# A change to a kernel

A Trainium2 kernel in raw Bass. Each change is traced through the code before it is run; then its result is given, and at the end why.

## The inputs

The reference program's inputs, by name, type and shape:

~~~text
x: float32 [4, 256, 256]
fside_BxSxS_0: float32 [4, 256, 256]
cond_512: float32 [4, 64]
L0_cond_w: float32 [256]
L0_cond_u: float32 [256]
L0_ffn_router: float32 [256, 8]
L0_ffn_w_up_gate: float32 [8, 256, 352]
L0_ffn_w_down: float32 [8, 176, 256]
L0_ffn_shared_w_up_gate: float32 [256, 1408]
L0_ffn_shared_w_down: float32 [704, 256]
L1_cond_w: float32 [256]
L1_cond_u: float32 [256]
L1_ffn_W_up: float32 [256, 256]
L1_ffn_W_down: float32 [256, 256]
L1_ffn_W_gate: float32 [8, 256]
L1_ffn_W_expert: float32 [256, 256]
~~~

## The kernel

This version passes the check below. Parts that the changes do not touch are left out, as marked.

~~~python
from contextlib import ExitStack
import concourse.bass as bass
from concourse import mybir
F32 = mybir.dt.float32
F32R = mybir.dt.float32r
BF16 = mybir.dt.bfloat16
U32 = mybir.dt.uint32
ALU = mybir.AluOpType
ACT = mybir.ActivationFunctionType
AX = mybir.AxisListType
P = 128
B, T, C = 4, 256, 256
CH = C // P
NT = B * T // P
TB = T // P
E, CAP = 8, 320
I, J = 176, 704
IA = 112
IB = I - IA
JC = J // P
JR = J - JC * P
SLOTS = E * CAP
EXP30 = 10686474581524.463
ROUNDS = ((0, 2), (2, 3), (3, 4))
NCHUNK = JC + 1
L1W = CH * (3 * C + E)
SPLIT = 1
TURN_AT = {1: 6, 2: 11, 3: 14}
ROUTE_AT = (7, 12, 14)
RANK_AT = (8, 13, 14)
STEPS0 = (5, 1, 1, 1, 0, 2, 3, 1, 1, 1, 1, 1, 1, 2, 0)
STEPS1 = (0, 0, 1, 1, 1, 1, 1, 1, 1, 2, 1, 2, 1, 2, 1, 2, 1, 2, 1, 1, 0)
WEIGHTS_AT = (9, 10)
CAP1_AT = (14, 15, 16, 17)
DOWN_BEHIND = (7, 13, 18)
TAKE_BEHIND = (14, 16)
def adaln_ffn(nc, x_cm, x_tm, k_cm, cond, wu, router, sup, sdn, mup, mdn, l1w, out):
    slots_in = nc.dram_tensor("slots_in", (SLOTS, C), F32).ap()
    slots_out = nc.dram_tensor("slots_out", (SLOTS, C), F32).ap()
    with ExitStack() as ctx:
        def sb(name, shape, dt=F32):
            return ctx.enter_context(nc.sbuf_tensor(name, shape, dt))
        def sem(name):
            return ctx.enter_context(nc.semaphore(name))
        def sems(name, n):
            return [sem(f"{name}{i}") for i in range(n)]
        k = sb("k", [P, B, CH, T])
        xc = sb("xc", [P, B, CH, T])
        xt = sb("xt", [P, NT, C])
        ek = sb("ek", [P, B, CH, T])
        ekv = sb("ekv", [P, B, CH, T])
        euk = sb("euk", [P, 2, B, CH, T])
        nf = sb("nf", [P, CH, T])
        nb = sb("nb", [P, CH, T + 1])
        df = sb("df", [P, CH, T])
        db = sb("db", [P, CH, T + 1])
        euv = sb("euv", [P, CH, T])
        htok = sb("htok", [P, NT, C])
        wu_s = sb("wu_s", [P, 4, CH])
        cond_s = sb("cond_s", [P, B, 64])
        zsum = sb("zsum", [P, B])
        gate_t = sb("gate_t", [P, 3, B])
        halfp = sb("halfp", [P, B])
        oscale = sb("oscale", [P, B])
        ew = sb("ew", [P, 2, 2, CH])
        decay = sb("decay", [P, 2, B, CH])
        turn = sb("turn", [P, CH, P + E])
        sup_s = sb("sup_s", [P, CH * 2 * J])
        sdn_s = sb("sdn_s", [P, NCHUNK, C])
        mup_s = sb("mup_s", [P, 2, 2, CH, 2 * I])
        mup_w = sb("mup_w", [P, 2, 2, CH, 2 * I], F32R)
        mdn_s = sb("mdn_s", [IA, E, 2, C])
        l1_w = sb("l1_w", [P, 2, L1W], F32R)
        ident = sb("ident", [P, P])
        before = sb("before", [P, P], BF16)
        ones = sb("ones", [P, P], BF16)
        iota_e = sb("iota_e", [P, E])
        gate_a = sb("gate_a", [P, 2, CAP])
        hid = sb("hid", [P, 2, NCHUNK, T])
        buf = sb("buf", [P, 2, 5, C])
        bufT = sb("bufT", [P, 2, 2, CH, 2 * CAP], F32R)
        hidm = sb("hidm", [IA, 2, 2, CAP])
        outb = sb("outb", [P, 2, 3, C])
        zero = outb[:].rearrange("p k r d -> p (k r d)")[:, 0:512]
        got = ek[:].rearrange("p b c t -> p (b c t)").rearrange("p (k n d) -> p k n d", k=2, n=TB * 2)
        got2 = ekv[:].rearrange("p b c t -> p (b c t)").rearrange("p (k n d) -> p k n d", k=2, n=TB * 2)
        h1 = hid[:, 0, 0:2 * CH].rearrange("p (k c) t -> p k c t", k=2)
        l1_s = htok[:].rearrange("p n d -> p (n d)")[:, 0:L1W]
        h1_w, hid1_w = (bufT[:].rearrange("p k q c s -> p (k q c s)")[:, i * 4 * CH * T:(i + 1) * 4 * CH * T]
                        .rearrange("p (k q c t) -> p k q c t", k=2, q=2, c=CH) for i in range(2))
        lg = sb("lg", [P, NT, E])
        top8 = sb("top8", [P, NT, 8])
        idx8 = sb("idx8", [P, NT, 8], U32)
        eidx = sb("eidx", [P, 2, NT])
        oh = sb("oh", [P, 2, NT, E])
        hot = sb("hot", [P, NT, E], BF16)
        ohp = sb("ohp", [P, 2, NT, E])
        pos = sb("pos", [P, 2, NT])
        posc = sb("posc", [P, 2, NT])
        over = sb("over", [P, 2, NT])
        slot = sb("slot", [P, 2, NT])
        valid = sb("valid", [P, 2, NT])
        put_at = sb("put_at", [P, 2, NT], U32)
        get_at = sb("get_at", [P, 2, NT], U32)
        dtop = sb("dtop", [P, NT])
        dth = sb("dth", [P, NT])
        cw = sb("cw", [P, 2, NT])
        top1 = sb("top1", [P, B, TB, 8])
        dtop1 = sb("dtop1", [P, B, TB])
        dth1 = sb("dth1", [P, B, TB])
        rw = sb("rw", [P, B, 3, TB])
        def bank(name):
            return ctx.enter_context(nc.psum_tensor(name, [P, 512], F32))
        hb = [bank(f"hb{i}") for i in range(4)]
        dn = [bank(f"dn{i}") for i in range(2)]
        tp = [bank(f"tp{i}") for i in range(2)]
        shared = [("shared", b, j) for b in range(B) for j in range(NCHUNK)]
        chunks = shared[:(B - 1) * NCHUNK + SPLIT]
        nearly = len(chunks)
        chunks += [("expert", e, j) for e in range(E) for j in range(2)]
        nlate = len(chunks)
        chunks += shared[nearly:]
        nchunks = len(chunks)
        chunk_banks, unit = [], 0
        for kind, _, j in chunks:
            n = 2 if kind == "expert" and j == 0 else 1
            chunk_banks.append([(unit + i) % 4 for i in range(n)])
            unit += n
        steps1 = [(b, i) for b in range(B) for i in range(7)]
        plan1 = []
        for c in range(nlate):
            n = STEPS1[c - ROUTE_AT[-1]] if c >= ROUTE_AT[-1] else 0
            plan1.append([steps1.pop(0) for _ in range(n)])
        plan1.append(steps1)
        exp_order = [(0, 0), (0, 1), (0, 2), (0, 3), (1, 0), (1, 1), (1, 2), (1, 3)]
        exp_count, n_exp = {}, 3
        for l, b in exp_order:
            n_exp += CH + (l == 0)
            exp_count[l, b] = n_exp
        EXP0 = [exp_count[0, b] for b in range(B)]
        EXP1 = [exp_count[1, b] for b in range(B)]
        def chunk_before(c):
            need = 0
            for b_ in chunk_banks[c]:
                last = max((i for i in range(c) if b_ in chunk_banks[i]), default=-1)
                need = max(need, last + 1)
            return need
        ld_k, ld_x = sems("ld_k", B), sems("ld_x", B)
        ld_small, ld_cond, ld_router = sem("ld_small"), sem("ld_cond"), sem("ld_router")
        ld_sup, ld_sdn, ld_xt = sems("ld_sup", 3), sem("ld_sdn"), sem("ld_xt")
        ld_mup, ld_mdn = sems("ld_mup", E // 2), sem("ld_mdn")
        mup_hi = sem("mup_hi")
        mup_ready = sem("mup_ready")
        ld_l1 = sem("ld_l1")
        consts = sem("consts")
        zeroed = sem("zeroed")
        ek_capped = sem("ek_capped")
        capped = sem("capped")
        prep = sem("prep")
        scan_ready = sem("scan_ready")
        exp_done = sem("exp_done")
        tanh_done = sem("tanh_done")
        vec = sem("vec")
        h0_ready = sem("h0_ready")
        htp_ready = sem("htp_ready")
        htok_ready = sem("htok_ready")
        lg_ready = sem("lg_ready")
        den_ready = sem("den_ready")
        hot_ready = sem("hot_ready")
        pos_ready = sem("pos_ready")
        dtop_ready = sem("dtop_ready")
        dth_ready = sem("dth_ready")
        put_ready = sem("put_ready")
        routed = sem("routed")
        up_ready = sem("up_ready")
        silu_ready = sem("silu_ready")
        hid_ready = sem("hid_ready")
        sh_ready = sem("sh_ready")
        sh_taken = sem("sh_taken")
        scattered = sem("scattered")
        ld_head = sems("ld_head", E // 2)
        ld_buf = sems("ld_buf", E // 2)
        btp_ready = sem("btp_ready")
        bufT_hi = sem("bufT_hi")
        bufT_ready = sem("bufT_ready")
        mo_ready = sem("mo_ready")
        mo_taken = sem("mo_taken")
        written = sems("written", 2)
        q1_ready = sem("q1_ready")
        gathered = sems("gathered", B)
        x1_ready = sem("x1_ready")
        x1T_ready = sem("x1T_ready")
        tanh1_done = sem("tanh1_done")
        l1_hi, l1_ready = sem("l1_hi"), sem("l1_ready")
        h1_gated = sem("h1_gated")
        h1_hi = sem("h1_hi")
        h1_ready = sem("h1_ready")
        up1_ready = sem("up1_ready")
# ... lines 199 to 210 left out
        def got_of(b, j, i):
            g = got if b < 2 else got2
            return g[:, j, (b % 2) * TB + i]
        def store_expert(sp, e):
            sp.wait_ge(mo_taken, 2 * (e + 1))
            rows = slots_out[e * CAP:(e + 1) * CAP]
            sp.dma_start(rows[0:2 * P].rearrange("(r p) d -> p r d", p=P), outb[:, e % 2, 0:2]).then_inc(written[e % 2], 16)
            sp.dma_start(rows[2 * P:CAP], outb[0:CAP - 2 * P, e % 2, 2]).then_inc(written[e % 2], 16)
        @block.sync
        def _(sp):
# ... lines 221 to 228 left out
            sp.dma_start(xc[:, 1], x_cm[:, 1]).then_inc(ld_x[1], 16)
            for i, (a, z) in enumerate(((0, 1024), (1024, 2048), (2048, 2 * CH * J))):
                sp.dma_start(sup_s[:, a:z], sup[:, a:z]).then_inc(ld_sup[i], 16)
            sp.dma_start(xc[:, 2], x_cm[:, 2]).then_inc(ld_x[2], 16)
            sp.dma_start(sdn_s[:, 0:JC], sdn[0:JC * P].rearrange("(j p) d -> p j d", p=P)).then_inc(ld_sdn, 16)
            sp.dma_start(sdn_s[0:JR, JC], sdn[JC * P:J]).then_inc(ld_sdn, 16)
            sp.dma_start(xc[:, 3], x_cm[:, 3]).then_inc(ld_x[3], 16)
            sp.dma_start(xt[:], x_tm).then_inc(ld_xt, 16)
            sp.wait_ge(consts, 1)
            for i in range(10):
                sp.dma_start(slots_in[i * 256:(i + 1) * 256].rearrange("(p r) d -> p (r d)", r=2),
                             zero).then_inc(zeroed, 16)
            def load_mup(q):
                if q >= 2:
                    sp.wait_ge(mup_ready, 2 * (q - 1))
                sp.dma_start(mup_s[:, q % 2], mup[:, 2 * q:2 * q + 2]).then_inc(ld_mup[q], 16)
            load_mup(0)
            sp.dma_start(mdn_s[:, :, 0], mdn[:, 0:IA].rearrange("e i d -> i e d")).then_inc(ld_mdn, 16)
            sp.dma_start(mdn_s[0:IB, :, 1], mdn[:, IA:I].rearrange("e i d -> i e d")).then_inc(ld_mdn, 16)
            load_mup(1)
            def load_pair(q):
                if q >= 2:
                    sp.wait_ge(btp_ready, 3 * (q - 1))
                rows = slots_in[q * 2 * CAP:(q + 1) * 2 * CAP].rearrange("(r p) d -> p r d", p=P)
                sp.dma_start(buf[:, q % 2, 0:2], rows[:, 0:2]).then_inc(ld_head[q], 16)
                sp.dma_start(buf[:, q % 2, 2:], rows[:, 2:]).then_inc(ld_buf[q], 16)
            sp.wait_ge(scattered, 16 * 2 * NT)
            load_pair(0)
            load_pair(1)
            sp.dma_start(l1_s, l1w).then_inc(ld_l1, 16)
            for q in range(E // 2):
                if q + 2 < E // 2:
                    load_pair(q + 2)
                    load_mup(q + 2)
                store_expert(sp, 2 * q)
                store_expert(sp, 2 * q + 1)
            for n in range(NT):
                sp.wait_ge(y_done, n + 1)
                sp.dma_start(out[n * P:(n + 1) * P], xt[:, n]).then_inc(stored, 16)
            sp.wait_ge(stored, 16 * NT)
        @block.gpsimd
        def _(pool):
            nc.gpsimd.memset(zero, 0.0).then_inc(consts, 1)
            nc.gpsimd.memset(ident[:], 0.0).then_inc(consts, 1)
            nc.gpsimd.memset(ones[:], 1.0).then_inc(consts, 1)
            for e in range(E):
                nc.gpsimd.memset(iota_e[:, e:e + 1], float(e)).then_inc(consts, 1)
            pool.wait_ge(consts, 3 + E)
            nc.gpsimd.affine_select(out=ident[:], in_=ident[:], compare_op=ALU.not_equal, fill=1.0, base=0,
                                    pattern=[[-1, P]], channel_multiplier=1).then_inc(consts, 1)
            for c in range(CH):
                eye = turn[:, c, c * E:c * E + P]
                nc.gpsimd.affine_select(out=eye, in_=zero[:, 0:P], compare_op=ALU.not_equal, fill=1.0, base=0,
                                        pattern=[[-1, P]], channel_multiplier=1).then_inc(consts, 1)
            nc.gpsimd.affine_select(out=before[:], in_=ones[:], compare_op=ALU.is_ge, fill=0.0, base=-1,
                                    pattern=[[1, P]], channel_multiplier=-1).then_inc(consts, 1)
            steps = [0]
            def made(ins):
                steps[0] += 1
                ins.then_inc(prep, 1)
                return steps[0]
            def add_den(l, b):
                pool.wait_ge(scan_ready, 8 * (l * B + b) + 4)
                made(nc.gpsimd.tensor_tensor(df[:], euk[:, l, b], df[:], ALU.add))
            def add_num(l, b):
                pool.wait_ge(scan_ready, 8 * (l * B + b) + 8)
                made(nc.gpsimd.tensor_tensor(nf[:], euv[:] if l == 0 else k[:, b], nf[:], ALU.add))
            for b in range(B):
                pool.wait_ge(ek_capped, b + 1)
                made(nc.gpsimd.tensor_tensor(ekv[:, b], ek[:, b], k[:, b], ALU.mult))
                if steps[0] > 1:
                    pool.wait_ge(prep, steps[0] - 1)
                pool.wait_ge(capped, b + 1)
                pool.wait_ge(prep, made(nc.gpsimd.tensor_tensor(euv[:], euk[:, 0, b], k[:, b], ALU.mult)))
                add_den(0, b)
                add_num(0, b)
            def split_mup(e):
                pool.wait_ge(mup_hi, e + 1)
                nc.gpsimd.tensor_tensor(mup_w[:, e % 2, 1], mup_s[:, (e // 2) % 2, e % 2], mup_w[:, e % 2, 0].bitcast(F32),
                                        ALU.subtract).then_inc(mup_ready, 1)
            pool.wait_ge(zeroed, 160)
            for r, (b0, b1) in enumerate(ROUNDS):
                if r == 1:
                    split_mup(0)
                    split_mup(1)
                pool.wait_ge(put_ready, r + 1)
                pool.wait_ge(htok_ready, b1 * TB)
                for n in range(b0 * TB, b1 * TB):
                    for j in range(2):
                        nc.gpsimd.indirect_dma_start(
                            out=slots_in, out_offset=bass.IndirectOffsetOnAxis(ap=put_at[:, j, n:n + 1], axis=0),
                            in_=htok[:, n], in_offset=None, bounds_check=SLOTS - 1, oob_is_err=False).then_inc(scattered, 16)
            def help1(c):
                for b, step in plan1[c]:
                    if step == 0:
                        pool.wait_ge(capped, B + b + 1)
                        pool.wait_ge(prep, made(nc.gpsimd.tensor_tensor(k[:, b], euk[:, 1, b], k[:, b], ALU.mult)))
                        add_den(1, b)
                    elif step == 1:
                        add_num(1, b)
            for c in range(nearly):
                help1(c)
            for e in range(E):
# ... lines 332 to 334 left out
                if e >= E - 2:
                    half = slice((e - E + 2) * L1W // 2, (e - E + 3) * L1W // 2)
                    pool.wait_ge(l1_hi, e - E + 3)
                    nc.gpsimd.tensor_tensor(l1_w[:, 1, half], l1_s[:, half], l1_w[:, 0, half].bitcast(F32), ALU.subtract).then_inc(l1_ready, 1)
                help1(nearly + 2 * e + 1)
            help1(nlate)
            pool.wait_ge(written[0], 32 * (E // 2))
            pool.wait_ge(written[1], 32 * (E // 2))
            pool.wait_ge(q1_ready, B)
            pool.wait_ge(routed, 1)
            for b in range(B):
                for i in range(TB):
                    for j in range(2):
                        nc.gpsimd.indirect_dma_start(
                            out=got_of(b, j, i), out_offset=None, in_=slots_out,
                            in_offset=bass.IndirectOffsetOnAxis(ap=get_at[:, j, b * TB + i:b * TB + i + 1], axis=0)).then_inc(gathered[b], 16)
            for b in range(1, B - 1):
                pool.wait_ge(h1_hi, CH * (b + 2))
                nc.gpsimd.tensor_tensor(h1_w[:, (b + 1) % 2, 1, 1], h1[:, (b + 1) % 2, 1], h1_w[:, (b + 1) % 2, 0, 1].bitcast(F32),
                                        ALU.subtract).then_inc(h1_ready, 1)
                for i in range(TB):
                    n = b * TB + i
                    pool.wait_ge(ex_taken, n + 1)
                    nc.gpsimd.tensor_tensor(xt[:, n], euv[:, i], xt[:, n], ALU.add).then_inc(ex_added, 1)
        @block.scalar
        def _(act):
# ... lines 361 to 366 left out
            def exps(l, b):
                if l == 0:
                    act.wait_ge(ld_k[b], 16)
                    nc.scalar.activation(ek[:, b], k[:, b], ACT.Exp).then_inc(exp_done, 1)
                for c in range(CH):
                    nc.scalar.activation(euk[:, l, b, c], k[:, b, c], ACT.Exp, bias=wu_s[:, 2 + l, c:c + 1]).then_inc(exp_done, 1)
            def tanh_x(b):
                act.wait_ge(ld_x[b], 16)
                nc.scalar.activation(xc[:, b], xc[:, b], ACT.Tanh, scale=0.5).then_inc(tanh_done, 1)
# ... lines 376 to 383 left out
            def turned(b):
                act.wait_ge(htp_ready, b + 1)
                for i in range(TB):
                    rows = tp[i][:, 0:2 * (P + E)].rearrange("p (c d) -> p c d", d=P + E)[:, :, 0:P]
                    nc.scalar.copy(htok[:, b * TB + i].rearrange("p (c d) -> p c d", d=P), rows).then_inc(htok_ready, 1)
                for i in range(TB):
                    nc.scalar.copy(lg[:, b * TB + i], tp[i][:, P:P + E]).then_inc(lg_ready, 1)
            def silu(c):
# ... lines 392 to 396 left out
                if kind == "shared":
                    if j < JC:
                        src, dst = bank0[:, 0:T], gate_a[:, c % 2, 0:T]
                    else:
                        src, dst = bank0[P - JR:P, 0:T], gate_a[0:JR, c % 2, 0:T]
                elif j == 0:
                    src, dst = bank0[0:IA, 0:CAP], gate_a[0:IA, c % 2]
                else:
                    src, dst = bank0[P - IB:P, 0:CAP], gate_a[0:IB, c % 2]
                nc.scalar.activation(dst, src, ACT.Silu).then_inc(silu_ready, 1)
            def take_bufT(t):
                q, i = divmod(t, 3)
                act.wait_ge(btp_ready, t + 1)
                n = min(2, 5 - 2 * i)
                dst = bufT[:, q % 2, 0, :, 2 * i * P:(2 * i + n) * P]
                src = tp[t % 2][:, 0:n * CH * P].rearrange("p (c s) -> p c s", c=CH)
                nc.scalar.copy(dst, src).then_inc(bufT_hi, 1)
            def high_mup(e):
                if e % 2 == 0:
                    act.wait_ge(ld_mup[e // 2], 16)
                if e >= 2:
                    act.wait_ge(up_ready, nearly + 2 * (e - 1))
                nc.scalar.copy(mup_w[:, e % 2, 0], mup_s[:, (e // 2) % 2, e % 2]).then_inc(mup_hi, 1)
            def take_out(e):
                if e >= 2:
                    act.wait_ge(written[e % 2], 32 * (e // 2))
                act.wait_ge(mo_ready, 2 * e + 1)
                nc.scalar.copy(outb[:, e % 2, 0:2], dn[0][:].rearrange("p (r d) -> p r d", r=2)).then_inc(mo_taken, 1)
                act.wait_ge(mo_ready, 2 * e + 2)
                nc.scalar.copy(outb[0:CAP - 2 * P, e % 2, 2], dn[1][0:CAP - 2 * P, 0:C]).then_inc(mo_taken, 1)
            turned(0)
            for c in range(nearly):
# ... lines 429 to 432 left out
                if c in WEIGHTS_AT:
                    high_mup(WEIGHTS_AT.index(c))
                for r, (b0, b1) in enumerate(ROUNDS):
                    if c == ROUTE_AT[r]:
                        act.wait_ge(dtop_ready, r + 1)
# ... lines 438 to 461 left out
            def tanh_x1(b):
                act.wait_ge(x1T_ready, b + 1)
                if b >= 2:
                    act.wait_ge(ex_ready, b - 1)
                nc.scalar.activation(h1[:, b % 2], tp[b % 2][:].rearrange("p (c t) -> p c t", c=CH), ACT.Tanh, scale=0.5).then_inc(tanh1_done, 1)
            def high_h1(b):
                for c in range(CH):
                    act.wait_ge(h1_gated, CH * b + c + 1)
                    nc.scalar.copy(h1_w[:, b % 2, 0, c], h1[:, b % 2, c]).then_inc(h1_hi, 1)
# ... lines 471 to 489 left out
        def _(v):
            ticks = [0]
            def tick(ins):
                ticks[0] += 1
                ins.then_inc(vec, 1)
                return ticks[0]
            def after(n):
                v.wait_ge(vec, n)
# ... lines 498 to 505 left out
            def decays(l, b):
                return tick(nc.vector.tensor_scalar(decay[:, l, b], ew[:, 1, l], halfp[:, b:b + 1], None, ALU.mult))
            after(decays(0, 0))
            def scans(src, fwd, bwd, dec, b):
                for c in range(CH):
                    d = dec[c].to_broadcast([P, T])
                    nc.vector.tensor_tensor_scan(fwd[:, c], d, src[:, b, c], 0.0, ALU.mult, ALU.add).then_inc(scan_ready, 1)
                    nc.vector.tensor_tensor_scan(rev(bwd[:, c, 0:T]), d, rev(src[:, b, c]), 0.0, ALU.mult, ALU.add).then_inc(scan_ready, 1)
            def both_ways(out, fwd, bwd, dec):
                for c in range(CH):
                    n = tick(nc.vector.scalar_tensor_tensor(out=out[:, c], in0=bwd[:, c, 1:T + 1], scalar=dec[c],
                                                            in1=fwd[:, c], op0=ALU.mult, op1=ALU.add))
                after(n)
            def cap_ek(b):
                v.wait_ge(exp_done, EXP0[b] - CH)
                nc.vector.tensor_scalar(ek[:, b], ek[:, b], EXP30, None, ALU.min).then_inc(ek_capped, 1)
            def cap_euk(l, b):
                v.wait_ge(exp_done, (EXP0, EXP1)[l][b])
                nc.vector.tensor_scalar(euk[:, l, b], euk[:, l, b], EXP30, None, ALU.min).then_inc(capped, 1)
            def wkv(l, b, step):
                eu = euk[:, l, b]
                dec = [decay[:, l, b, c:c + 1] for c in range(CH)]
                den, num = (df[:], nf[:]) if l == 0 else (ek[:, b], ekv[:, b])
                den_sum = 4 * b + 3 if l == 0 else 4 * B + 3 * b + 2
                if step == 0:
                    if l == 0 and b == 0:
# ... lines 532 to 540 left out
                    scans(ekv, nf, nb, dec, b)
                    if l == 0 and b + 1 < B:
                        cap_ek(b + 1)
                        cap_euk(0, b + 1)
                elif step == 2:
                    v.wait_ge(prep, den_sum)
                    both_ways(df, df, db, dec)
                    nc.vector.tensor_scalar(den, df[:], 1e-8, None, ALU.max).then_inc(den_ready, 1)
                elif step == 3:
                    v.wait_ge(prep, den_sum + 1)
                    both_ways(num, nf, nb, dec)
                elif step < 6:
                    v.wait_ge(den_ready, l * B + b + 1)
                    half = den[:, step - 4]
                    after(tick(nc.vector.reciprocal(half, half)))
                elif l == 0:
                    after(tick(nc.vector.scalar_tensor_tensor(out=nf[:], in0=nf[:], scalar=oscale[:, b:b + 1],
                                                              in1=df[:], op0=ALU.mult, op1=ALU.mult)))
                    v.wait_ge(tanh_done, b + 1)
                    nc.vector.scalar_tensor_tensor(out=xc[:, b], in0=xc[:, b], scalar=1.0, in1=nf[:],
                                                   op0=ALU.add, op1=ALU.mult).then_inc(h0_ready, 1)
                    v.wait_ge(h0_ready, b + 1)
                else:
                    nc.vector.scalar_tensor_tensor(out=eu, in0=num, scalar=oscale[:, b:b + 1],
                                                   in1=den, op0=ALU.mult, op1=ALU.mult).then_inc(q1_ready, 1)
                    v.wait_ge(q1_ready, b + 1)
            def hidden(c):
                v.wait_ge(silu_ready, c + 1)
                banks = [hb[i] for i in chunk_banks[c]]
                kind, b, j = chunks[c]
                if kind == "shared":
                    if b >= 2:
                        v.wait_ge(sh_ready, b - 1)
                    if j < JC:
                        up, g, dst = banks[0][:, T:2 * T], gate_a[:, c % 2, 0:T], hid[:, b % 2, j]
                    else:
                        up, g, dst = banks[0][0:JR, 0:T], gate_a[0:JR, c % 2, 0:T], hid[0:JR, b % 2, j]
                else:
                    e = b
                    if e >= 2:
                        v.wait_ge(mo_ready, 2 * (e - 1))
                    if j == 0:
                        up, g, dst = banks[1][0:IA, 0:CAP], gate_a[0:IA, c % 2], hidm[:, e % 2, 0]
                    else:
                        up, g, dst = banks[0][0:IB, 0:CAP], gate_a[0:IB, c % 2], hidm[0:IB, e % 2, 1]
                nc.vector.tensor_tensor(dst, up, g, ALU.mult).then_inc(hid_ready, 1)
            def split_bufT(t):
                q, i = divmod(t, 3)
                v.wait_ge(bufT_hi, t + 1)
                n = min(2, 5 - 2 * i)
                at = slice(2 * i * P, (2 * i + n) * P)
                src = tp[t % 2][:, 0:n * CH * P].rearrange("p (c s) -> p c s", c=CH)
                nc.vector.tensor_tensor(bufT[:, q % 2, 1, :, at], src, bufT[:, q % 2, 0, :, at].bitcast(F32),
                                        ALU.subtract).then_inc(bufT_ready, 1)
            def take_shared(b):
                v.wait_ge(sh_ready, b + 1)
                if b == 0:
                    v.wait_ge(ld_xt, 16)
                t = xt[:, b * TB:(b + 1) * TB]
                nc.vector.tensor_tensor(t, dn[b % 2][:].rearrange("p (n d) -> p n d", n=TB), t, ALU.add).then_inc(sh_taken, 1)
            def route(r):
                b0, b1 = ROUNDS[r]
                s = slice(b0 * TB, b1 * TB)
                n = (b1 - b0) * TB
                if r == 0:
                    v.wait_ge(consts, 7 + E)
                for i in range(s.start, s.stop):
                    v.wait_ge(lg_ready, i + 1)
                    last = tick(nc.vector.max(top8[:, i], lg[:, i]))
                after(last)
                for i in range(s.start, s.stop):
                    last = tick(nc.vector.max_index(idx8[:, i], top8[:, i], lg[:, i]))
                nc.vector.tensor_tensor(dtop[:, s], top8[:, s, 0], top8[:, s, 1], ALU.subtract).then_inc(dtop_ready, 1)
                after(last)
                after(tick(nc.vector.tensor_copy(eidx[:, :, s], idx8[:, s, 0:2].rearrange("p n j -> p j n"))))
                iota = iota_e[:].unsqueeze(1).to_broadcast([P, n, E])
                for j in range(2):
                    last = tick(nc.vector.tensor_tensor(oh[:, j, s], eidx[:, j, s].unsqueeze(2).to_broadcast([P, n, E]), iota, ALU.is_equal))
                after(last)
                nc.vector.tensor_tensor(hot[:, s], oh[:, 0, s], oh[:, 1, s], ALU.add).then_inc(hot_ready, 1)
            def place(r):
                b0, b1 = ROUNDS[r]
                s = slice(b0 * TB, b1 * TB)
                v.wait_ge(pos_ready, r + 1)
                counts = tp[0][:, s.start * E:s.stop * E].rearrange("p (n e) -> p n e", e=E)
                for j in range(2):
                    last = tick(nc.vector.tensor_tensor(ohp[:, j, s], counts, oh[:, j, s], ALU.mult))
                after(last)
                after(tick(nc.vector.tensor_reduce(pos[:, :, s], ohp[:, :, s], AX.X, ALU.add)))
                tick(nc.vector.scalar_tensor_tensor(out=slot[:, :, s], in0=eidx[:, :, s], scalar=float(CAP), in1=pos[:, :, s],
                                                    op0=ALU.mult, op1=ALU.add))
                after(tick(nc.vector.tensor_scalar(over[:, :, s], pos[:, :, s], float(CAP), float(2 * SLOTS), ALU.is_ge, ALU.mult)))
                nc.vector.tensor_tensor(put_at[:, :, s], slot[:, :, s], over[:, :, s], ALU.add).then_inc(put_ready, 1)
            def fetch():
                tick(nc.vector.tensor_scalar(posc[:], pos[:], float(CAP - 1), None, ALU.min))
                after(tick(nc.vector.tensor_scalar(valid[:], pos[:], float(CAP), None, ALU.is_lt)))
                tick(nc.vector.scalar_tensor_tensor(out=get_at[:], in0=eidx[:], scalar=float(CAP), in1=posc[:],
                                                    op0=ALU.mult, op1=ALU.add))
                v.wait_ge(dth_ready, len(ROUNDS))
                tick(nc.vector.tensor_scalar(cw[:, 0], dth[:], 0.5, 0.5, ALU.mult, ALU.add))
                after(tick(nc.vector.tensor_scalar(cw[:, 1], dth[:], -0.5, 0.5, ALU.mult, ALU.add)))
                nc.vector.tensor_tensor(cw[:], cw[:], valid[:], ALU.mult).then_inc(routed, 1)
# ... lines 643 to 649 left out
            for c in range(nearly):
                for _ in range(STEPS0[c] if c < len(STEPS0) else 0):
                    wkv(*steps0.pop(0))
                for r in range(len(ROUNDS)):
# ... lines 654 to 703 left out
            def gate_x1(b):
                v.wait_ge(tanh1_done, b + 1)
                for c in range(CH):
                    nc.vector.scalar_tensor_tensor(out=h1[:, b % 2, c], in0=h1[:, b % 2, c], scalar=1.0, in1=euk[:, 1, b, c],
                                                   op0=ALU.add, op1=ALU.mult).then_inc(h1_gated, 1)
            def low_h1(b):
                for c in range(CH if b < 2 else 1):
                    v.wait_ge(h1_hi, CH * b + c + 1)
                    nc.vector.tensor_tensor(h1_w[:, b % 2, 1, c], h1[:, b % 2, c], h1_w[:, b % 2, 0, c].bitcast(F32),
                                            ALU.subtract).then_inc(h1_ready, 1)
# ... lines 714 to 718 left out
            for b in range(B):
# ... lines 720 to 747 left out
                for i in range(TB):
                    n_ = b * TB + i
                    if direct:
                        v.wait_ge(ex_taken, n_ + 1)
                    else:
                        v.wait_ge(ex_added, n_ - TB + 1)
                    v.wait_ge(y_ready, n_ + 1)
                    nc.vector.tensor_tensor(xt[:, n_], dn[i][:, 0:C], xt[:, n_], ALU.add).then_inc(y_done, 1)
        @block.tensor
        def _(pe):
            def mm(dst, w, m, first, last):
                return nc.tensor.matmul(dst, w, m, start=first, stop=last)
            def split_mm(dst, w, m, first, last):
                mm(dst, w[0], m[0], first, False)
                mm(dst, w[0], m[1], False, False)
                return mm(dst, w[1], m[0], False, last)
            def turn_rows(b):
                pe.wait_ge(h0_ready, b + 1)
                if b >= 1:
                    pe.wait_ge(lg_ready, b * TB)
                for r in range(1, len(ROUNDS)):
                    if b == ROUNDS[r][0]:
                        pe.wait_ge(put_ready, r)
                for i in range(TB):
                    for c in range(CH):
                        at = c * P
                        last = nc.tensor.matmul(tp[i][:, at:at + P + E], xc[:, b, c, i * P:(i + 1) * P], turn[:, c],
                                                start=c == 0, stop=c == CH - 1, skip_group_check=True)
                last.then_inc(htp_ready, 1)
            def shared_up(u):
                _, b, j = chunks[u]
                if b == 0 and j % 2 == 0:
                    pe.wait_ge(ld_sup[j // 2], 16)
                if chunk_before(u):
                    pe.wait_ge(hid_ready, chunk_before(u))
                bank_ = hb[chunk_banks[u][0]]
                for half in range(2 if j < JC else 1):
                    for c in range(CH):
                        wcols = 2 * P if j < JC else 2 * JR
                        at = j * CH * 2 * P + c * wcols + half * P
                        last = mm(bank_[:, half * T:half * T + T], sup_s[:, at:at + P], xc[:, b, c], c == 0, c == CH - 1)
                last.then_inc(up_ready, 1)
            def shared_down(b, tiles=range(TB)):
                if b == 0:
                    pe.wait_ge(ld_sdn, 32)
                last_chunk = chunks.index(("shared", b, JC))
                pe.wait_ge(hid_ready, last_chunk)
                if b >= 2:
                    pe.wait_ge(sh_taken, b - 1)
                if b == B - 1:
                    pe.wait_ge(mo_taken, 2 * E)
                for i in tiles:
                    for j in range(NCHUNK):
                        rows = P if j < JC else JR
                        if j == JC and i == 0:
                            pe.wait_ge(hid_ready, last_chunk + 1)
                        last = mm(dn[b % 2][:, i * C:(i + 1) * C], hid[0:rows, b % 2, j, i * P:(i + 1) * P], sdn_s[0:rows, j],
                                  j == 0, j == NCHUNK - 1)
                if i == TB - 1:
                    last.then_inc(sh_ready, 1)
            def ranks(r):
                b0, b1 = ROUNDS[r]
                n0, n1 = b0 * TB, b1 * TB
                pe.wait_ge(hot_ready, r + 1)
                pe.wait_ge(lg_ready, b1 * TB)
                mm(tp[0][:, n0 * E:n1 * E], before[:], hot[:, n0:n1], True, n1 == 1)
                for n in range(n1 - 1):
                    lo = max(n + 1, n0)
                    last = mm(tp[0][:, lo * E:n1 * E], ones[:], hot[:, n:n + 1].to_broadcast([P, n1 - lo, E]), False, n == n1 - 2)
                last.then_inc(pos_ready, 1)
            pe.wait_ge(consts, 7 + E)
            pe.wait_ge(ld_router, 32)
            turn_rows(0)
            for u in range(nearly):
                for b, at in TURN_AT.items():
                    if u == at:
                        turn_rows(b)
                shared_up(u)
                for r in range(len(ROUNDS)):
                    if u == RANK_AT[r]:
                        ranks(r)
                if u in DOWN_BEHIND:
                    shared_down(DOWN_BEHIND.index(u))
            def slots_T(t):
                q, i = divmod(t, 3)
                if i < 2:
                    pe.wait_ge((ld_head, ld_buf)[i][q], 16)
                if t >= 2:
                    pe.wait_ge(bufT_ready, t - 1)
                else:
                    pe.wait_ge(put_ready, len(ROUNDS))
                n = min(2, 5 - 2 * i)
                for c in range(CH):
                    for k_ in range(n):
                        at = (c * n + k_) * P
                        last = nc.tensor.transpose(tp[t % 2][:, at:at + P], buf[:, q % 2, 2 * i + k_, c * P:(c + 1) * P], ident[:])
                last.then_inc(btp_ready, 1)
            def expert_up(e):
                pe.wait_ge(mup_ready, e + 1)
                pe.wait_ge(bufT_ready, 3 * (e // 2) + 2 + e % 2)
                for j in range(2):
                    u = nearly + 2 * e + j
                    pe.wait_ge(hid_ready, chunk_before(u))
                    for half in range(2 - j):
                        at, m = (half * IA, IA) if j == 0 else (2 * IA, 2 * IB)
                        for c in range(CH):
                            w = [mup_w[:, e % 2, part, c, at:at + m] for part in range(2)]
                            x_ = [bufT[:, (e // 2) % 2, part, c, (e % 2) * CAP:(e % 2 + 1) * CAP] for part in range(2)]
                            last = split_mm(hb[chunk_banks[u][half]][0:m, 0:CAP], w, x_, c == 0, c == CH - 1)
                    last.then_inc(up_ready, 1)
            def expert_down(e):
                if e == 0:
                    pe.wait_ge(sh_taken, B - 1)
                    pe.wait_ge(ld_mdn, 32)
                pe.wait_ge(hid_ready, nearly + 2 * e + 2)
                for r in range(3):
                    m = min(P, CAP - r * P)
                    if e >= 1 and r != 1:
                        pe.wait_ge(mo_taken, 2 * (e - 1) + (1 if r == 0 else 2))
                    for j, rows in enumerate((IA, IB)):
                        last = mm(dn[r // 2][0:m, (r % 2) * C:(r % 2 + 1) * C], hidm[0:rows, e % 2, j, r * P:r * P + m],
                                  mdn_s[0:rows, e, j], j == 0, j == 1)
                    if r >= 1:
                        last.then_inc(mo_ready, 1)
            for t in range(3):
                slots_T(t)
            for e in range(E + 1):
                turned_pair = e % 2 == 0 and e + 2 < E
                t = 3 * (e // 2 + 1)
                if e < E:
                    expert_up(e)
                if turned_pair:
                    slots_T(t)
                    slots_T(t + 1)
                if e % 2 == 1 and e + 1 < E:
                    slots_T(3 * (e + 1) // 2 + 2)
                if e >= 1:
                    expert_down(e - 1)
            for u in range(nlate, nchunks):
                shared_up(u)
            shared_down(B - 1, range(TB - 1))
            def turn_x1(b):
                if b >= 2:
                    pe.wait_ge(tanh1_done, b - 1)
                for i in range(TB):
                    pe.wait_ge(x1_ready, b * TB + i + 1)
                    for c in range(CH):
                        last = nc.tensor.transpose(tp[b % 2][:, c * T + i * P:c * T + (i + 1) * P], xt[:, b * TB + i, c * P:(c + 1) * P], ident[:])
                last.then_inc(x1T_ready, 1)
            pe.wait_ge(bufT_ready, 3 * (E // 2))
            turn_x1(0)
            shared_down(B - 1, range(TB - 1, TB))
            for b in range(B):
                pe.wait_ge(h1_ready, CH * (b + 1))
                if b == 0:
                    pe.wait_ge(l1_ready, 2)
                if b >= 2:
                    pe.wait_ge(hid1_ready, b - 1)
                for o in range(CH):
                    for c in range(CH):
                        at = c * C + o * P
                        last = split_mm(hb[b % 2][:, o * T:(o + 1) * T], [l1_w[:, part, at:at + P] for part in range(2)],
                                        [h1_w[:, b % 2, part, c] for part in range(2)], c == 0, c == CH - 1)
                last.then_inc(up1_ready, 1)
# ... lines 912 to 921 left out
                if b >= 1:
                    pe.wait_ge(y_done, b * TB)
                else:
                    pe.wait_ge(sh_taken, B)
                pe.wait_ge(hid1_ready, b + 1)
                for i in range(TB):
                    for c in range(CH):
                        at = CH * C + c * C
                        last = split_mm(dn[i][:, 0:C], [hid1_w[:, b % 2, part, c, i * P:(i + 1) * P] for part in range(2)],
                                        [l1_w[:, part, at:at + C] for part in range(2)], c == 0, c == CH - 1)
                    last.then_inc(y_ready, 1)
def rev(a):
    return a[:, ::-1]
def _lay_out(x, fside_BxSxS_0, cond_512, L0_cond_w, L0_cond_u, L0_ffn_router, L0_ffn_w_up_gate, L0_ffn_w_down,
# ... lines 936 to 938 left out
    def channels(a):
        return a.transpose(2, 0, 1).reshape(CH, P, B, T).transpose(1, 2, 0, 3)
    def rows(w):
        return w.reshape(CH, P, -1).transpose(1, 0, 2)
    g, u = L0_ffn_shared_w_up_gate[:, :J], L0_ffn_shared_w_up_gate[:, J:]
    sup = [rows(np.concatenate([g[:, j * P:(j + 1) * P], u[:, j * P:(j + 1) * P]], 1)).reshape(P, -1) for j in range(JC)]
    sup.append(rows(np.concatenate([u[:, JC * P:], g[:, JC * P:]], 1)).reshape(P, -1))
    m = L0_ffn_w_up_gate
    mg, mu = m[:, :, :I], m[:, :, I:]
    mup = np.concatenate([mg[..., :IA], mu[..., :IA], mu[..., IA:], mg[..., IA:]], 2)
    return {
        "x_cm": channels(x),
# ... lines 951 to 953 left out
        "wu": np.stack([L0_cond_w, L1_cond_w, L0_cond_u, L1_cond_u]).reshape(4, CH, P).transpose(2, 0, 1),
        "router": rows(L0_ffn_router),
        "sup": np.concatenate(sup, 1),
        "sdn": L0_ffn_shared_w_down,
        "mup": mup.reshape(E, CH, P, 2 * I).transpose(2, 0, 1, 3),
        "mdn": L0_ffn_w_down,
        "l1w": np.concatenate([rows(w).reshape(P, -1) for w in (
            L1_ffn_W_up.T, L1_ffn_W_down.T, np.concatenate([L1_ffn_W_expert, L1_ffn_W_gate.T], 1))], 1),
    }
def kernel(**inputs):
    import numpy as np
    import concourse.bacc as bacc
    from concourse.bass_utils import run_bass_kernel_spmd
    arrays = {n: np.ascontiguousarray(a) for n, a in _lay_out(**{n: np.asarray(a) for n, a in inputs.items()}).items()}
    nc = bacc.Bacc("TRN2", target_bir_lowering=False, num_devices=1)
    args = {n: nc.dram_tensor(n, a.shape, F32, kind="ExternalInput").ap() for n, a in arrays.items()}
    out = nc.dram_tensor("out", (B * T, C), F32, kind="ExternalOutput").ap()
    adaln_ffn(nc, **args, out=out)
    r = run_bass_kernel_spmd(nc, [arrays], core_ids=[0])
    return r.results[0]["out"].reshape(B, T, C)
~~~

## The check

Each version is built for the chip and then run in the instruction-level simulator with its race detector on. The run must end, and the outputs must be finite and agree with the reference within bounds. A version can fail by a data race, a semaphore race, a deadlock, NaN or inf, wrong values, a read of memory that it has not written, or a refusal by the build. The simulator fills memory that was never written with NaN and refuses most reads of bytes that still belong to an earlier tile.

## Change 1, to the kernel above

~~~diff
--- before.py
+++ after.py
@@ -20,6 +20,7 @@
 JC = J // P
 JR = J - JC * P
 SLOTS = E * CAP
+SLOT_TILES = (CAP + P - 1) // P
 EXP30 = 10686474581524.463
 ROUNDS = ((0, 2), (2, 3), (3, 4))
 NCHUNK = JC + 1
@@ -79,7 +80,7 @@
         hid = sb("hid", [P, 2, NCHUNK, T])
         buf = sb("buf", [P, 2, 5, C])
         bufT = sb("bufT", [P, 2, 2, CH, 2 * CAP], F32R)
-        hidm = sb("hidm", [IA, 2, 2, CAP])
+        hidm = sb("hidm", [IA, 2, 2, SLOT_TILES * P])
         outb = sb("outb", [P, 2, 3, C])
         zero = outb[:].rearrange("p k r d -> p (k r d)")[:, 0:512]
         got = ek[:].rearrange("p b c t -> p (b c t)").rearrange("p (k n d) -> p k n d", k=2, n=TB * 2)
@@ -153,6 +154,7 @@
         mup_ready = sem("mup_ready")
         ld_l1 = sem("ld_l1")
         consts = sem("consts")
+        padded = sem("padded")
         zeroed = sem("zeroed")
         ek_capped = sem("ek_capped")
         capped = sem("capped")
@@ -282,6 +284,11 @@
                                         pattern=[[-1, P]], channel_multiplier=1).then_inc(consts, 1)
             nc.gpsimd.affine_select(out=before[:], in_=ones[:], compare_op=ALU.is_ge, fill=0.0, base=-1,
                                     pattern=[[1, P]], channel_multiplier=-1).then_inc(consts, 1)
+            pool.wait_ge(consts, 7 + E)
+            pads = (hid[JR:P, :, JC], sdn_s[JR:P, JC], hidm[IB:IA, :, 1], mdn_s[IB:IA, :, 1], hidm[0:IB, :, 1, CAP:], hidm[:, :, 0, CAP:])
+            for i, pad in enumerate(pads):
+                nc.gpsimd.memset(pad, 0.0).then_inc(padded, 1)
+                pool.wait_ge(padded, i + 1)
             steps = [0]
             def made(ins):
                 steps[0] += 1
@@ -580,9 +587,9 @@
                     if e >= 2:
                         v.wait_ge(mo_ready, 2 * (e - 1))
                     if j == 0:
-                        up, g, dst = banks[1][0:IA, 0:CAP], gate_a[0:IA, c % 2], hidm[:, e % 2, 0]
+                        up, g, dst = banks[1][0:IA, 0:CAP], gate_a[0:IA, c % 2], hidm[:, e % 2, 0, 0:CAP]
                     else:
-                        up, g, dst = banks[0][0:IB, 0:CAP], gate_a[0:IB, c % 2], hidm[0:IB, e % 2, 1]
+                        up, g, dst = banks[0][0:IB, 0:CAP], gate_a[0:IB, c % 2], hidm[0:IB, e % 2, 1, 0:CAP]
                 nc.vector.tensor_tensor(dst, up, g, ALU.mult).then_inc(hid_ready, 1)
             def split_bufT(t):
                 q, i = divmod(t, 3)
@@ -790,6 +797,7 @@
             def shared_down(b, tiles=range(TB)):
                 if b == 0:
                     pe.wait_ge(ld_sdn, 32)
+                    pe.wait_ge(padded, 6)
                 last_chunk = chunks.index(("shared", b, JC))
                 pe.wait_ge(hid_ready, last_chunk)
                 if b >= 2:
@@ -798,10 +806,9 @@
                     pe.wait_ge(mo_taken, 2 * E)
                 for i in tiles:
                     for j in range(NCHUNK):
-                        rows = P if j < JC else JR
                         if j == JC and i == 0:
                             pe.wait_ge(hid_ready, last_chunk + 1)
-                        last = mm(dn[b % 2][:, i * C:(i + 1) * C], hid[0:rows, b % 2, j, i * P:(i + 1) * P], sdn_s[0:rows, j],
+                        last = mm(dn[b % 2][:, i * C:(i + 1) * C], hid[:, b % 2, j, i * P:(i + 1) * P], sdn_s[:, j],
                                   j == 0, j == NCHUNK - 1)
                 if i == TB - 1:
                     last.then_inc(sh_ready, 1)
@@ -860,13 +867,12 @@
                     pe.wait_ge(sh_taken, B - 1)
                     pe.wait_ge(ld_mdn, 32)
                 pe.wait_ge(hid_ready, nearly + 2 * e + 2)
-                for r in range(3):
-                    m = min(P, CAP - r * P)
+                for r in range(SLOT_TILES):
                     if e >= 1 and r != 1:
                         pe.wait_ge(mo_taken, 2 * (e - 1) + (1 if r == 0 else 2))
-                    for j, rows in enumerate((IA, IB)):
-                        last = mm(dn[r // 2][0:m, (r % 2) * C:(r % 2 + 1) * C], hidm[0:rows, e % 2, j, r * P:r * P + m],
-                                  mdn_s[0:rows, e, j], j == 0, j == 1)
+                    for j in range(2):
+                        last = mm(dn[r // 2][:, (r % 2) * C:(r % 2 + 1) * C], hidm[:, e % 2, j, r * P:(r + 1) * P],
+                                  mdn_s[:, e, j], j == 0, j == 1)
                     if r >= 1:
                         last.then_inc(mo_ready, 1)
             for t in range(3):
~~~

### Trace

**Step 1. The diff, hunk by hunk.**
- Constants: `SLOT_TILES = (CAP + P - 1) // P` = 447 // 128 = 3.
- `hidm`: last dim 320 becomes 384.
- New semaphore `padded`.
- Pool: a wait on `consts`, then six memsets over parts of `hid`, `sdn_s`, `hidm`, `mdn_s`, each incrementing `padded` and waited on.
- Vector `hidden`: the expert destinations gain `0:CAP`.
- PE `shared_down`: wait `padded` 6 at b = 0; all 128 rows are contracted for every j.
- PE `expert_down`: three tiles with 128 output partitions and 112 contraction rows for both j; banks dn[0] and dn[1].

**Step 2. Does the larger `hidm` fit?** Growth is 2·2·64·4 = 1024 bytes per partition. The total, in bytes:
- k, xc, xt, ek, ekv at 8192 each and euk 16384: 57344.
- nf, nb, df, db, euv: 10256, giving 67600. htok 8192: 75792.
- wu_s through decay 1248 and turn 1088: 78128.
- sup_s 11264, sdn_s 6144, mup_s 11264, mup_w 11264, mdn_s 16384: 134448.
- l1_w 2·1552·4 = 12416; ident, before, ones, iota_e 1056: 147920.
- gate_a 2560, hid 12288, buf 10240, bufT 20480: 193488.
- hidm 6144, outb 6144: 205776. Routing tensors lg through rw: 2976, giving 208752.

The Trainium skill's SBUF page gives about 208 KiB usable. That leaves about 4,000, and rounding small tensors to 32 bytes costs only a few hundred. The left-out lines 199 to 210 could hold an allocation, which the print does not show. The printed sum fits.

**Step 3. Can the new Pool wait be met?** `pool.wait_ge(consts, 7 + E)` needs 15. Increments before it are three memsets, E = 8 iota memsets, one affine_select for `ident`, CH = 2 for `turn`, one for `before`: 3+8+1+2+1 = 15. All are issued ahead of the wait, and none waits on another engine. The six `padded` waits see values 1 to 6 in turn, one increment outstanding each time. The PE wait for 6 can be met only by all six. Pool has not yet reached `ek_capped`, so no engine cycle can form here: these instructions depend on Pool alone.

**Step 4. Which bytes do the pads cover?** JR = 704 − 640 = 64, IA = 112, IB = 64.
- `hid[64:128, :, 5]`: both slots, 256 columns.
- `sdn_s[64:128, 5]`: 256 columns.
- `hidm[64:112, :, 1]`: both slots, all 384 columns.
- `mdn_s[64:112, :, 1]`: every expert.
- `hidm[0:64, :, 1, 320:384]` and `hidm[:, :, 0, 320:384]`.

Each is an fp32 SBUF operand on Pool, starting at partition 0 or 64, with its partitions in dim 0. No pad touches PSUM.

**Step 5. Does a pad race with another writer?** SP writes `sdn_s[:, 0:JC]` and `sdn_s[0:JR, JC]`, which excludes rows 64 to 127 of chunk 5. It writes `mdn_s[:, :, 0]` and `mdn_s[0:IB, :, 1]`, which excludes rows 64 to 111 of half 1. Vector writes `hid[0:JR, b % 2, j]` for j = 5, and whole partitions only for j < 5. Its `hidm` writes now stop at column 320, and j = 1 stops at row 64. Every intersection is empty. The later alias `h1` is `hid[:, 0, 0:4]`, so chunk 5 is outside it as well. Thus pads remain zero across slot reuse, with no need to refill them.

**Step 6. Is every new PE read written and ordered?** For shared b = 0, j = 5, the lower 64 rows of `hid` come from `hidden` and are covered by `pe.wait_ge(hid_ready, last_chunk + 1)`. The upper rows come from pad 1. `sdn_s` rows come from the two loads behind `ld_sdn` 32 and from pad 2. For b = 1 pad 1 filled slot 1; b = 2 and b = 3 reuse slots 0 and 1. The final split call at i = 1 follows its i = 0 call, so both waits have already passed on PE.

For expert e = 0, r = 0: j = 0 reads 112 rows, columns 0:128, all from Vector. j = 1 reads 64 Vector rows and 48 zero rows; the weights likewise have 64 loaded and 48 zero rows. At r = 2, columns are 256:384: 256:320 from Vector, 320:384 from pads 5 and 6, with rows 64:112 of half 1 from pad 3. `expert_down` lacks its own `padded` wait, but PE executes `shared_down(0)` at u = 7, before any expert, and waits for 6 there. The same holds at e = 7 with slot 1. No uninitialised NaN enters the contraction.

**Step 7. Do wider outputs disturb PSUM?** At r = 2 the output is `dn[1][:, 0:256]`, 128 partitions by 1024 bytes, inside one bank. Partitions 64 to 127 are new here. At e = 0, `sh_taken` 3 shows that shared batches 0, 1 and 2 were evacuated from both banks. At e = 1, r = 2 waits for `mo_taken` 2, which follows the copy from dn[1]; at e = 7 it waits for 14. ACT copies only `dn[1][0:64, 0:C]`, so the added zero output rows are never consumed. `shared_down(3)` waits for `mo_taken` 16 before overwriting dn[1].

At r = 0 and 1 both groups occupy disjoint columns of dn[0], and each finishes j = 0, 1 before the next starts. The PSUM page's warning about a first matmul clearing bits for a bank therefore hits no open group. The same is true of shared tiles i = 0 and 1, each closed at j = 5.

**Step 8. Are shapes and counts consistent?** Expert stationary is [112, 128], moving [112, 256], output [128, 256]. Shared is [128, 128] with [128, 256]. Vector's j = 0 output is [112, 320] with matching inputs; j = 1 is [64, 320]. `mo_ready` still rises twice per expert, at r = 1 and r = 2, so the 2e + 1 and 2e + 2 waits match. Added contraction terms are zero times zero, so sums keep their values.

**Step 9. Weighing.** The left-out `combine`, `silu` and tail lines could contain further uses, but no printed line conflicts. The riskiest access is PE's expert read of padded `hidm` and `mdn_s` with no local wait. It is closed by `pe.wait_ge(padded, 6)` in the earlier `shared_down(0)` on the same queue. The forecast is that the version passes.

Verdict before the run: it passes the check (chance of passing: 93 in 100).

### Result

The version passed the check. It also gave the right result on a Trainium2 chip.

## Why change 1 passed

A near version failed with a data race:

~~~text
RaceCondition: Serialization hazard (Pool instruction with Q7 core 4 writing SBUF partitions 64-79 then Pool instruction with Q7 core 0 writing SBUF partitions 64-79): the earlier instruction is Pool instruction #20 and engine Pool is only synchronized with Pool instructions through #15 when the current instruction issues; two Q7 cores both reading, or both writing, the same 16 SBUF partitions at the same time can corrupt data and hang the Pool engine (seen on trn2 hardware). Make the Pool engine wait for the earlier instruction's completion before it issues the current one.
Earlier instruction:
[cut]
~~~

From that version to this one:

~~~diff
--- before.py
+++ after.py
@@ -285,10 +285,9 @@
             nc.gpsimd.affine_select(out=before[:], in_=ones[:], compare_op=ALU.is_ge, fill=0.0, base=-1,
                                     pattern=[[1, P]], channel_multiplier=-1).then_inc(consts, 1)
-            nc.gpsimd.memset(hid[JR:P, :, JC], 0.0).then_inc(padded, 1)
-            nc.gpsimd.memset(sdn_s[JR:P, JC], 0.0).then_inc(padded, 1)
-            nc.gpsimd.memset(hidm[IB:IA, :, 1], 0.0).then_inc(padded, 1)
-            nc.gpsimd.memset(mdn_s[IB:IA, :, 1], 0.0).then_inc(padded, 1)
-            nc.gpsimd.memset(hidm[0:IB, :, 1, CAP:], 0.0).then_inc(padded, 1)
-            nc.gpsimd.memset(hidm[:, :, 0, CAP:], 0.0).then_inc(padded, 1)
+            pool.wait_ge(consts, 7 + E)
+            pads = (hid[JR:P, :, JC], sdn_s[JR:P, JC], hidm[IB:IA, :, 1], mdn_s[IB:IA, :, 1], hidm[0:IB, :, 1, CAP:], hidm[:, :, 0, CAP:])
+            for i, pad in enumerate(pads):
+                nc.gpsimd.memset(pad, 0.0).then_inc(padded, 1)
+                pool.wait_ge(padded, i + 1)
             steps = [0]
             def made(ins):
~~~

The easiest place to break is the run of Pool memsets. By the settled fact, Q7 cores are counted from the operand's start partition. An instruction that starts at partition 0 writes partitions 64-79 with core 4. A memset that starts at JR = IB = 64 writes them with core 0.

The near version had neither `pool.wait_ge(consts, 7 + E)` nor `pool.wait_ge(padded, i + 1)`. Its message names "Q7 core 4 writing SBUF partitions 64-79 then Pool instruction with Q7 core 0". That fits the affine_select on `before[:]`, which starts at 0, followed by the memset of `hid[JR:P, :, JC]`. The pair is likely, since the message's instruction text is cut.

Here the `consts` wait covers all 15 earlier increments, so `before` is complete before the first pad. Each later pad waits for the one ahead of it. That covers the second conflict: `mdn_s[IB:IA, :, 1]`, start 64, writes partitions 64-79 with core 0, and the last pad, `hidm[:, :, 0, CAP:]`, start 0, writes them with core 4. The pad between them, `hidm[0:IB, :, 1, CAP:]`, ends at partition 63 and shares no partitions with `mdn_s[IB:IA, :, 1]`. The different tensors do not help, because the hazard concerns cores sharing 16 partitions and not shared bytes.

The rule comes from the message. The Trainium skill's GPSIMD page supports the part that consecutive Pool instructions are no barrier between the cores.

The trace in hindsight. The forecast was right, but the trace never tested the risk that the near version met. Step 3 counted the deciding waits correctly (15 on `consts`, then 1 to 6 on `padded`) and used them only to exclude a hang. Step 4 noted starts at "partition 0 or 64" without asking which Q7 core serves partitions 64-79.

Step 9 is false: "The riskiest access is PE's expert read". The riskiest accesses are the Pool memsets that change start partition, and `pool.wait_ge(consts, 7 + E)` and `pool.wait_ge(padded, i + 1)` close them.

The recounted 208752 bytes and about 4,000 left hold. The pass settles the doubt over unseen allocations in step 2 and over left-out users in step 9.

To carry over. When Pool memsets over partial partition ranges are added, compare each start partition with those of all earlier Pool instructions not yet waited for, not only the one directly before.
